# A change to a kernel

A Trainium2 kernel in raw Bass. Each change is traced through the code before it is run; then its result is given, and at the end why.

## The kernel

This version passes the check below. Parts that the changes do not touch are left out, as marked.

~~~python
from contextlib import ExitStack
import concourse.bass as bass
from concourse import mybir
F32 = mybir.dt.float32
F16 = mybir.dt.float16
I32 = mybir.dt.int32
ALU = mybir.AluOpType
ACT = mybir.ActivationFunctionType
AX_X = mybir.AxisListType.X
P = 128
# ... lines 11 to 16 stand in the diff
FAR = 1 << 20
LNC = 7
def gnn_ffn_kernel(nc, x, src, dst, gnn_W, gnn_b, Wr, br, W1, b1, g1, be1, m1, v1,
                   W2, b2, g2, be2, m2, v2, Wo, bo, out):
    N, D = x.shape
    E = src.shape[0]
    NE, _, H = W1.shape
    T = 125
    assert N % (2 * T) == 0 and D == 2 * P and H == 2 * P
    PAIRS = N // (2 * T)
    KD = D // P
    KC = 2 * KD
    EB = BLK * P
    BLOCKS = -(-E // EB)
# ... lines 31 to 37 stand in the diff
    STEPS = COLS // LNC
    BQ = -(-BLOCKS // BLK)
    h_rows = nc.dram_tensor("h_rows", (N, 2 * D), F16, kind="Internal").ap()
    with ExitStack() as ctx:
        def sb(name, shape, dt=F32):
            return ctx.enter_context(nc.sbuf_tensor(name, shape, dt))
        def bank(name):
            return ctx.enter_context(nc.psum_tensor(name, [P, 512], F32))
        def sem(name):
# ... lines 47 to 58 stand in the diff
        bn_rows = sb("bn_rows", [NE * KD, 10, P])
        bn_root = sb("bn_root", [NE * KD, 2, P])
        bn_v = sb("bn_v", [NE * KD, 2, P])
        bn_a = sb("bn_a", [NE * KD, 2, P])
        bn_fold = sb("bn_fold", [NE * KD, 4, P])
        bn = sb("bn", [P, 4, NE * KD])
# ... lines 65 to 67 left out
        ident = sb("ident", [P, P])
# ... lines 69 to 79 left out
        xrow = sb("xrow", [T, 2, 2, D])
        cat = sb("cat", [T, 2, 2, D])
        tmp = sb("tmp", [T, 2, D])
        deg = sb("deg", [T, 2, 2])
        catT = sb("catT", [P, 2, KC * T])
        x1 = sb("x1", [T, 2, D])
        st = sb("st", [T, 2, 6])
        mv = sb("mv", [T, 2, 2])
        rs = sb("rs", [T, 2])
# ... lines 89 to 118 stand in the diff
        dst_f = w2_flat[:, CJ * P:2 * CJ * P].rearrange("p (j e) -> p j e", e=P)
        agg_ps = [bank("agg0"), bank("agg1")]
        small = bank("small")
        turn = bank("turn")
        up1 = bank("up1")
        up2 = bank("up2")
        down = [bank("down0"), bank("down1")]
        DEG, LOG, GT = 0, 8, 32
# ... lines 127 to 129 left out
        s_idx_turned = sem("s_idx_turned")
# ... lines 131 to 139 left out
        s_zero = sem("s_zero")
        s_small_w = sem("s_small_w")
        s_bnp = sem("s_bnp")
        s_bn_turned = sem("s_bn_turned")
# ... lines 144 to 154 stand in the diff
        s_h_hi = sem("s_h_hi")
        s_h_lo = sem("s_h_lo")
        s_h_out = [sem(f"s_h_out{i}") for i in range(2)]
# ... lines 158 to 161 left out
        s_dve_past = sem("s_dve_past")
        s_ready = sem("s_ready")
        s_slot_free = sem("s_slot_free")
# ... lines 165 to 171 stand in the diff
        s_catT = sem("s_catT")
# ... lines 173 to 179 stand in the diff
        s_gate = sem("s_gate")
# ... lines 181 to 192 stand in the diff
        BN_IN = [v1, v2, g1, g2, b1, b2, m1, m2, be1, be2]
        ROUNDS = -(-CJ // 4)
        H_OUT = [16 * (len(range(i, STEPS, 2)) + (1 if (STEPS - 1) % 2 == i else 0)) for i in range(2)]
        def store_h(sp, k):
            sp.wait_ge(s_h_hi, k + 1)
            sp.wait_ge(s_h_lo, k + 1)
            if k < STEPS - 1:
                sp.dma_start(h_rows[k * LNC * P:(k + 1) * LNC * P, :].rearrange("(c p) d -> p c d", p=P),
                             h_parts[k % 2]).then_inc(s_h_out[k % 2], 16)
            else:
                c = FULL - k * LNC
                sp.dma_start(h_rows[k * LNC * P:FULL * P, :].rearrange("(c p) d -> p c d", p=P),
                             h_parts[k % 2][:, 0:c, :]).then_inc(s_h_out[k % 2], 16)
                sp.dma_start(h_rows[FULL * P:N, :], h_parts[k % 2][0:N - FULL * P, c, :])\
                    .then_inc(s_h_out[k % 2], 16)
        @block.sync
        def _(sp):
            sp.sem_inc(s_idx_free, RING)
            sp.wait_ge(s_idx_clear, 2)
# ... lines 212 to 222 left out
            sp.wait_ge(s_first_clear, 1)
            whole = E // (EB * BLK)
            sp.dma_start(first_i[0:whole, :].rearrange("p (j o) -> p j o", o=1),
                         dst[0:whole * BLK * EB].rearrange("(p j e) -> p j e", j=BLK, e=EB)[:, :, 0:1],
                         allow_slow_non_contiguous=True).then_inc(s_first, 16)
# ... lines 228 to 262 stand in the diff
                    sp.sem_inc(s_ready, 1)
                    sp.sem_inc(s_idx_free, 1)
        @block.gpsimd
        def _(pool):
# ... lines 267 to 269 left out
            pool.memset(ident[:, :], 0.0).then_inc(s_clear, 1)
# ... lines 271 to 279 left out
            pool.memset(zeros[:, :], 0.0).then_inc(s_zero, 1)
            for k in range(STEPS):
                pool.wait_ge(s_h_hi, k + 1)
                pool.tensor_tensor(h_parts[k % 2][:, :, D:2 * D], h_f[k % 2], h_parts[k % 2][:, :, 0:D],
                                   ALU.subtract).then_inc(s_h_lo, 1)
            pool.wait_ge(s_idx_at, 2 * ROUNDS)
            for i in range(2):
                pool.wait_ge(s_h_out[i], H_OUT[i])
            with pool.Fori(0, SPINS) as i:
                for half in range(2):
# ... lines 290 to 293 left out
                    pool.tensor_copy(idx_now[:, at:at + RING // 2 * BLK],
                                     src_at[:, bass.ds(i * (RING * BLK) + at, RING // 2 * BLK)]).then_inc(s_idx_now, 1)
                    pool.wait_ge(s_idx_now, i * 2 + (half + 1))
                    for s in range(half * (RING // 2), (half + 1) * (RING // 2)):
                        pool.wait_ge(s_slot_free, i * RING + (s + 1))
                        pool.sem_inc(s_pool_past, 1)
                        for c in range(s * BLK, (s + 1) * BLK):
                            pool.indirect_dma_start(
                                ring[:, c, :], None, h_rows,
                                bass.IndirectOffsetOnAxis(ap=idx_now[:, c:c + 1], axis=0)).then_inc(s_landed[s], 16)
        @block.scalar
        def _(act):
            act.wait_ge(s_idx_in, 16 * 6)
            act.copy(src_f, src_rows).then_inc(s_idx_f, 1)
            act.copy(dst_f, dst_rows).then_inc(s_idx_f, 1)
            for n in range(2 * ROUNDS):
                j = n % ROUNDS * 4
                w = min(4, CJ - j) * P
                to = (src_at if n < ROUNDS else dst_at)[:, j * P:j * P + w]
                act.wait_ge(s_idx_turned, n + 1)
                act.copy(to, (up1 if n % 2 else up2)[:, 0:w]).then_inc(s_idx_at, 1)
            for k in range(STEPS):
                act.wait_ge(s_ln_nb, k + 1)
# ... lines 317 to 329 stand in the diff
                    .then_inc(s_wT, 1)
# ... lines 331 to 356 stand in the diff
                            act.activation(ex[:, j, :], lg[:, j, :], ACT.Exp, bias=nmx[:, j, :],
# ... lines 358 to 385 stand in the diff
            def link(ins):
                links[0] += 1
                ins.then_inc(s_d, 1)
                dve.wait_ge(s_d, links[0])
            def inverse_root(step, y, v, a, var, eps, scale):
                step(dve.tensor_scalar(v, var, eps, None, ALU.add))
                step(dve.tensor_scalar(a.bitcast(I32), v.bitcast(I32), 1, None, ALU.logical_shift_right))
                step(dve.tensor_scalar(y.bitcast(I32), a.bitcast(I32), -1.0, float(0x5F3759DF), ALU.mult, ALU.add))
                for n in range(3):
                    step(dve.tensor_tensor(a, y, y, ALU.mult))
                    step(dve.scalar_tensor_tensor(a, a, -0.5, v, ALU.mult, ALU.mult))
                    step(dve.scalar_tensor_tensor(y, a, 1.5, y, ALU.add, ALU.mult))
                if scale != 1.0:
                    step(dve.tensor_scalar(y, y, scale, None, ALU.mult))
            dve.wait_ge(s_first, 16 * (1 + BLOCKS % BLK))
            dve.wait_ge(s_const, 4)
            link(dve.tensor_copy(first_f[:, :], first_i[:, :]))
# ... lines 403 to 413 stand in the diff
                link(last)
                inverse_root(link, ln_up[:, k % 2, :], ln_v[:, :], ln_a[:, :], ln_mv[:, k % 2, :, 1], LN_EPS, UP)
                dve.scalar_tensor_tensor(ln_nb[:, k % 2, :], ln_mv[:, k % 2, :, 0], -1.0, ln_up[:, k % 2, :],
                                         ALU.mult, ALU.mult).then_inc(s_ln_nb, 1)
            def table():
                dve.wait_ge(s_count, 1)
                link(dve.memset(last_f[:, :], 0.0))
                link(dve.tensor_reduce(last_f[:, 1:TILES + 1],
                                       small[0:1, 0:TILES * BLK].rearrange("p (t j) -> p t j", j=BLK), AX_X, ALU.add))
                link(dve.tensor_scalar(last_f[:, :], last_f[:, :], 1.0, 0.0, ALU.subtract, ALU.max))
# ... lines 424 to 440 stand in the diff
            L0 = links[0]
            def one_hots(t):
                dve.sem_inc(s_dve_past, 1)
                b0 = dve.value_load(last_blk[0:1, bass.ds(t, 1)], min_val=0, max_val=BLOCKS - 1)
# ... lines 445 to 450 stand in the diff
                        node_row[:, :].unsqueeze(1).broadcast_to([P, BLK, P]), ALU.is_equal).then_inc(s_hot, 1)
# ... lines 452 to 526 stand in the diff
            pe.sem_inc(s_hot_free, HOT)
            pe.wait_ge(s_const, 4)
            pe.wait_ge(s_idx_f, 2)
            for n in range(2 * ROUNDS):
                j0 = n % ROUNDS * 4
                if n >= 2:
                    pe.wait_ge(s_idx_at, n - 1)
                for j in range(j0, min(j0 + 4, CJ)):
                    last = pe.transpose((up1 if n % 2 else up2)[:, (j - j0) * P:(j - j0 + 1) * P],
                                        (src_f if n < ROUNDS else dst_f)[:, j, :], ident[:, :])
                last.then_inc(s_idx_turned, 1)
# ... lines 538 to 540 left out
            pe.wait_ge(s_small_w, 16 * 15)
            for k in range(KC):
                for o in range(KD):
                    last = pe.transpose(down[k // 2][:, (k % 2 * KD + o) * P:(k % 2 * KD + o + 1) * P],
                                        w_raw[:, o, k * P:(k + 1) * P], ident[:, :])
                if k % 2:
                    last.then_inc(s_wT_turned, 1)
            pe.wait_ge(s_bnp, 1)
            for i in range(4):
                last = pe.transpose(turn[:, i * NE * KD:(i + 1) * NE * KD], bn_fold[:, i, :],
                                    ident[0:NE * KD, 0:NE * KD])
# ... lines 552 to 558 stand in the diff
                    r = ring[:, bass.ds(b % RING * BLK + c, 1), :].rearrange("p a b -> p (a b)")
                    m = pe.matmul(agg_ps[j][:, :], w, r, start=(first and c == 0), stop=False, skip_group_check=True)
                    if moved and c == 0:
                        m.then_inc(s_slot_free, 1)
                    last = pe.matmul(small[:, DEG + j:DEG + j + 1], w, ones16[:, :],
                                     start=(first and c == 0), stop=False, skip_group_check=True)
                last.then_inc(s_hot_free, 1)
            def tile_sum(g, j):
                t = g * 2 + j
                b0 = pe.value_load(last_blk[0:1, bass.ds(t, 1)], min_val=0, max_val=BLOCKS - 1)
                b1 = pe.value_load(last_blk[0:1, bass.ds(t + 1, 1)], min_val=0, max_val=BLOCKS - 1)
                add_block(b0, t, j, True, False)
                with pe.If(b0 < b1):
                    with pe.Fori(b0 + 1, b1 + 1) as b:
                        add_block(b, t, j, False, True)
# ... lines 574 to 663 stand in the diff
def kernel(**inputs):
    import numpy as _np
# ... lines 666 to 679 left out
~~~

## The check

Each version is built for the chip and then run in the instruction-level simulator with its race detector on. The run must end, and the outputs must be finite and agree with the reference within bounds. A version can fail by a data race, a semaphore race, a deadlock, NaN or inf, wrong values, a read of memory that it has not written, or a refusal by the build. The simulator fills memory that was never written with NaN and refuses most reads of bytes that still belong to an earlier tile.

## Change 1, to the kernel above

~~~diff
--- before.py
+++ after.py
@@ -11,6 +11,8 @@
 LN_EPS = 1e-5
 BN_EPS = 1e-3
 UP = 2048.0
+W_UP = 256.0
+H_UP = 16.0
 BLK = 4
 RING = 14
 HOT = 8
@@ -31,7 +33,7 @@
     SPINS = -(-BLOCKS // RING)
     CH = -(-E // P)
     CJ = -(-(SPINS * RING * BLK) // P)
-    TILES = 2 * PAIRS + 2
+    TILES = 2 * PAIRS
     FULL = N // P
     COLS = -(-N // P)
     assert COLS % LNC == 0
@@ -47,12 +49,13 @@
             return ctx.enter_context(nc.semaphore(name))
         ring = sb("ring", [P, RING * BLK, 2 * D], F16)
         hot = sb("hot", [P, HOT * BLK, P], F16)
-        w1 = sb("w1", [P, NE, KD, H])
-        w2 = sb("w2", [P, NE, KD, H])
-        wo = sb("wo", [P, NE, KD, D])
+        w1 = sb("w1", [P, NE, KD, 2, H], F16)
+        w2 = sb("w2", [P, NE, KD, 2, H], F16)
+        wo = sb("wo", [P, NE, KD, 2, D], F16)
         wT = sb("wT", [P, KC, D])
         w_raw = sb("w_raw", [P, KD, 2 * D])
-        wr = sb("wr", [P, KD, NE])
+        wr_f = sb("wr_f", [P, KD, NE])
+        wr = sb("wr", [P, 2, KD, NE], F16)
         bo_sb = sb("bo_sb", [NE, D])
         br_sb = sb("br_sb", [T, NE])
         gb_sb = sb("gb_sb", [T, D])
@@ -89,30 +92,35 @@
         rs_v = sb("rs_v", [T, 2])
         rs_a = sb("rs_a", [T, 2])
         xn = sb("xn", [T, 2, D])
-        xnT = sb("xnT", [P, KD, 2 * T])
+        xT = sb("xT", [P, 2, KD, 2 * T], F16)
         lg = sb("lg", [T, 2, NE])
         nmx = sb("nmx", [T, 2, 1])
         ex = sb("ex", [T, 2, NE])
         sm = sb("sm", [T, 2, 2])
         gate = sb("gate", [T, 2, NE])
         gateT = sb("gateT", [NE, 2 * T])
-        h1 = sb("h1", [P, 2, KD, 2 * T])
-        h2 = sb("h2", [P, 2, KD, 2 * T])
+        gate_down = sb("gate_down", [T, 2, NE])
+        z1 = sb("z1", [P, KD * D])
+        z2 = sb("z2", [P, KD * D])
+        h1 = sb("h1", [P, 2, 2, KD, 2 * T], F16)
+        h2 = sb("h2", [P, 2, 2, KD, 2 * T], F16)
         acc = sb("acc", [T, 2, 2, D])
         ring_f = ring[:, :, :].rearrange("p a b -> p (a b)").bitcast(F32)
         X_AT = LNC * D
-        x_in = [ring_f[:, i * X_AT:(i + 1) * X_AT].rearrange("p (c d) -> p c d", d=D) for i in range(3)]
-        h_f = [ring_f[:, (3 + i) * X_AT:(4 + i) * X_AT].rearrange("p (c d) -> p c d", d=D) for i in range(2)]
-        h_parts = [ring_f[:, (5 + i) * X_AT:(6 + i) * X_AT].bitcast(F16).rearrange("p (c d) -> p c d", d=2 * D)
+        XB = min(STEPS - 1, 6)
+        x_in = [ring_f[:, i * X_AT:(i + 1) * X_AT].rearrange("p (c d) -> p c d", d=D) for i in range(XB)]
+        h_parts = [ring_f[:, (XB + i) * X_AT:(XB + 1 + i) * X_AT].bitcast(F16).rearrange("p (c d) -> p c d", d=2 * D)
                    for i in range(2)]
+        w1_f = w1[:, :, :, :, :].rearrange("p a b c d -> p (a b c d)").bitcast(F32)
+        h_f = [w1_f[:, i * X_AT:(i + 1) * X_AT].rearrange("p (c d) -> p c d", d=D) for i in range(2)]
         ln_st = sb("ln_st", [P, 2, LNC, 6])
         ln_mv = sb("ln_mv", [P, 2, LNC, 2])
         ln_v = sb("ln_v", [P, LNC])
         ln_a = sb("ln_a", [P, LNC])
         ln_up = sb("ln_up", [P, 2, LNC])
         ln_nb = sb("ln_nb", [P, 2, LNC])
-        wo_flat = wo[:, :, :, :].rearrange("p a b c -> p (a b c)")
-        w2_flat = w2[:, :, :, :].rearrange("p a b c -> p (a b c)")
+        wo_flat = wo[:, :, :, :, :].rearrange("p a b c d -> p (a b c d)").bitcast(F32)
+        w2_flat = w2[:, :, :, :, :].rearrange("p a b c d -> p (a b c d)").bitcast(F32)
         src_rows = wo_flat[:, 0:CJ * P].bitcast(I32).rearrange("p (j e) -> p j e", e=P)
         dst_rows = wo_flat[:, CJ * P:2 * CJ * P].bitcast(I32).rearrange("p (j e) -> p j e", e=P)
         src_f = w2_flat[:, 0:CJ * P].rearrange("p (j e) -> p j e", e=P)
@@ -144,11 +152,12 @@
         s_bn = sem("s_bn")
         s_wT_turned = sem("s_wT_turned")
         s_wT = sem("s_wT")
-        s_w1 = sem("s_w1")
-        s_w2 = sem("s_w2")
-        s_wo = sem("s_wo")
+        s_w_in = [sem(f"s_w_in{i}") for i in range(2)]
+        s_w_hi = sem("s_w_hi")
+        s_w_lo = sem("s_w_lo")
+        s_wr = sem("s_wr")
         s_x_pad = sem("s_x_pad")
-        s_x_in = [sem(f"s_x_in{i}") for i in range(3)]
+        s_x_in = [sem(f"s_x_in{i}") for i in range(XB)]
         s_ln = sem("s_ln")
         s_ln_nb = sem("s_ln_nb")
         s_h_f = sem("s_h_f")
@@ -165,7 +174,7 @@
         s_hot = sem("s_hot")
         s_hot_free = sem("s_hot_free")
         s_agg = sem("s_agg")
-        s_rows_in = [sem(f"s_rows_in{i}") for i in range(2)]
+        s_moved = [sem(f"s_moved{i}") for i in range(2)]
         s_d = sem("s_d")
         s_cat = sem("s_cat")
         s_cat_turned = sem("s_cat_turned")
@@ -173,7 +182,8 @@
         s_y = sem("s_y")
         s_xn = sem("s_xn")
         s_xn_turned = sem("s_xn_turned")
-        s_xnT = sem("s_xnT")
+        s_x_hi = sem("s_x_hi")
+        s_x_lo = sem("s_x_lo")
         s_log = sem("s_log")
         s_lg = sem("s_lg")
         s_ex = sem("s_ex")
@@ -181,12 +191,15 @@
         s_gate_turned = sem("s_gate_turned")
         s_gateT = sem("s_gateT")
         s_up1 = sem("s_up1")
-        s_h1 = sem("s_h1")
+        s_z1 = sem("s_z1")
+        s_h1_hi = sem("s_h1_hi")
+        s_h1_lo = sem("s_h1_lo")
         s_up2 = sem("s_up2")
-        s_h2 = sem("s_h2")
+        s_z2 = sem("s_z2")
+        s_h2_hi = sem("s_h2_hi")
+        s_h2_lo = sem("s_h2_lo")
         s_down = sem("s_down")
         s_acc = sem("s_acc")
-        s_out = [sem(f"s_out{i}") for i in range(2)]
         block = ctx.enter_context(nc.Block())
         def feature_rows(a):
             return a.rearrange("e (o f) -> (e o) f", f=P)
@@ -228,35 +241,39 @@
             for b in range(whole * BLK, BLOCKS):
                 sp.dma_start(first_i[whole:whole + 1, b - whole * BLK:b - whole * BLK + 1],
                              dst[b * EB:b * EB + 1].rearrange("(p e) -> p e", p=1)).then_inc(s_first, 16)
-            for k in range(STEPS):
-                if k >= 3:
-                    sp.wait_ge(s_h_f, k - 2)
+            def load_x(k):
+                if k >= XB:
+                    sp.wait_ge(s_h_f, k - XB + 1)
                 if k < STEPS - 1:
-                    sp.dma_start(x_in[k % 3], x[k * LNC * P:(k + 1) * LNC * P, :].rearrange(
-                        "(c p) d -> p c d", p=P)).then_inc(s_x_in[k % 3], 16)
+                    sp.dma_start(x_in[k % XB], x[k * LNC * P:(k + 1) * LNC * P, :].rearrange(
+                        "(c p) d -> p c d", p=P)).then_inc(s_x_in[k % XB], 16)
                 else:
                     sp.wait_ge(s_x_pad, 1)
                     c = FULL - k * LNC
-                    sp.dma_start(x_in[k % 3][:, 0:c, :], x[k * LNC * P:FULL * P, :].rearrange(
-                        "(c p) d -> p c d", p=P)).then_inc(s_x_in[k % 3], 16)
-                    sp.dma_start(x_in[k % 3][0:N - FULL * P, c, :], x[FULL * P:N, :]).then_inc(s_x_in[k % 3], 16)
-                if k == 1:
-                    sp.dma_start(w_raw[:, :, :], gnn_W.rearrange("(o p) k -> p o k", p=P)).then_inc(s_small_w, 16)
-                    for i, a in enumerate(BN_IN):
-                        sp.dma_start(bn_rows[:, i, :], feature_rows(a)).then_inc(s_small_w, 16)
-                    sp.dma_start(wr[:, :, :], Wr.rearrange("(k p) e -> p k e", p=P)).then_inc(s_small_w, 16)
-                    sp.dma_start(bo_sb[:, :], bo).then_inc(s_small_w, 16)
-                    sp.dma_start(br_sb[:, :], br.rearrange("(a e) -> a e", a=1).broadcast_to([T, NE]))\
-                        .then_inc(s_small_w, 16)
-                    sp.dma_start(gb_sb[:, :], gnn_b.rearrange("(a e) -> a e", a=1).broadcast_to([T, D]))\
-                        .then_inc(s_small_w, 16)
-                if k >= 1:
-                    store_h(sp, k - 1)
-            store_h(sp, STEPS - 1)
-            sp.dma_start(w1[:, :, :, :], W1.rearrange("e (k p) h -> p e k h", p=P)).then_inc(s_w1, 16)
-            sp.wait_ge(s_idx_turned, 2 * ROUNDS)
-            sp.dma_start(w2[:, :, :, :], W2.rearrange("e (k p) h -> p e k h", p=P)).then_inc(s_w2, 16)
-            sp.dma_start(wo[:, :, :, :], Wo.rearrange("e (k p) h -> p e k h", p=P)).then_inc(s_wo, 16)
+                    sp.dma_start(x_in[k % XB][:, 0:c, :], x[k * LNC * P:FULL * P, :].rearrange(
+                        "(c p) d -> p c d", p=P)).then_inc(s_x_in[k % XB], 16)
+                    sp.dma_start(x_in[k % XB][0:N - FULL * P, c, :], x[FULL * P:N, :]).then_inc(s_x_in[k % XB], 16)
+            for k in range(XB):
+                load_x(k)
+            for k in range(XB, STEPS):
+                store_h(sp, k - XB)
+                load_x(k)
+            for k in range(STEPS - XB, STEPS):
+                store_h(sp, k)
+            sp.dma_start(w_raw[:, :, :], gnn_W.rearrange("(o p) k -> p o k", p=P)).then_inc(s_small_w, 16)
+            for i, a in enumerate(BN_IN):
+                sp.dma_start(bn_rows[:, i, :], feature_rows(a)).then_inc(s_small_w, 16)
+            sp.dma_start(wr_f[:, :, :], Wr.rearrange("(k p) e -> p k e", p=P)).then_inc(s_small_w, 16)
+            sp.dma_start(bo_sb[:, :], bo).then_inc(s_small_w, 16)
+            sp.dma_start(br_sb[:, :], br.rearrange("(a e) -> a e", a=1).broadcast_to([T, NE])).then_inc(s_small_w, 16)
+            sp.dma_start(gb_sb[:, :], gnn_b.rearrange("(a e) -> a e", a=1).broadcast_to([T, D]))\
+                .then_inc(s_small_w, 16)
+            for n in range(3 * NE):
+                if n >= 2:
+                    sp.wait_ge(s_w_lo, n - 1)
+                sp.dma_start((z1, z2)[n % 2][:, :].rearrange("p (k h) -> p k h", h=H),
+                             (W1, W2, Wo)[n // NE][n % NE].rearrange("(k p) h -> p k h", p=P))\
+                    .then_inc(s_w_in[n % 2], 16)
             with sp.Fori(0, SPINS) as i:
                 for s in range(RING):
                     sp.wait_ge(s_landed[s], i * (16 * BLK) + 16 * BLK)
@@ -317,13 +334,15 @@
                 if k >= 2:
                     act.wait_ge(s_h_lo, k - 1)
                 for c in range(LNC):
-                    last = act.activation(h_f[k % 2][:, c, :], x_in[k % 3][:, c, :], ACT.Identity,
+                    last = act.activation(h_f[k % 2][:, c, :], x_in[k % XB][:, c, :], ACT.Identity,
                                           bias=ln_nb[:, k % 2, c:c + 1], scale=ln_up[:, k % 2, c:c + 1])
                 last.then_inc(s_h_f, 1)
                 act.wait_ge(s_h_f, k + 1)
                 if k >= 2:
                     act.wait_ge(s_h_out[k % 2], 16 * (k // 2))
                 act.copy(h_parts[k % 2][:, :, 0:D], h_f[k % 2]).then_inc(s_h_hi, 1)
+            act.wait_ge(s_small_w, 16 * 15)
+            act.mul(wr[:, 0, :, :], wr_f[:, :, :], W_UP).then_inc(s_wr, 1)
             for i in range(2):
                 act.wait_ge(s_wT_turned, i + 1)
                 act.mul(wT[:, 2 * i:2 * i + 2, :].rearrange("p a b -> p (a b)"), down[i][:, :], 1.0 / UP)\
@@ -331,26 +350,41 @@
             act.wait_ge(s_bn_turned, 1)
             act.copy(bn[:, :, :].rearrange("p a b -> p (a b)"), turn[:, 0:4 * NE * KD]).then_inc(s_bn, 1)
             act.wait_ge(s_bn, 1)
+            act.wait_ge(s_h_lo, STEPS)
+            for n in range(3 * NE):
+                act.wait_ge(s_w_in[n % 2], 16 * (n // 2 + 1))
+                act.mul((w1, w2, wo)[n // NE][:, n % NE, :, 0, :],
+                        (z1, z2)[n % 2][:, :].rearrange("p (k h) -> p k h", h=H), W_UP).then_inc(s_w_hi, 1)
+            act.wait_ge(s_w_lo, 3 * NE)
             def load_rows(t0, half):
                 for a, b in ((hrow, h_rows), (xrow, x)):
                     for j in range(2):
-                        act.dma_start(a[:, half, j, :], b[bass.ds(t0 + j * T, T), :]).then_inc(s_rows_in[half], 16)
-            def pair(g, g2, half):
-                for j in range(2):
-                    act.wait_ge(s_cat_turned, g * 2 + (j + 1))
-                    act.copy(catT[:, j, :], turn[:, 0:KC * T]).then_inc(s_catT, 1)
-                act.wait_ge(s_xn_turned, g + 1)
-                act.copy(xnT[:, :, :].rearrange("p a b -> p (a b)"), turn[:, 0:KD * 2 * T]).then_inc(s_xnT, 1)
+                        act.dma_start(a[:, half, j, :], b[bass.ds(t0 + j * T, T), :]).then_inc(s_moved[half], 16)
+            def cat_copy(p, j):
+                act.wait_ge(s_cat_turned, p * 2 + (j + 1))
+                act.copy(catT[:, j, :], turn[:, 0:KC * T]).then_inc(s_catT, 1)
+            def x_high(p):
+                act.wait_ge(s_xn_turned, p + 1)
+                act.copy(xT[:, 0, :, :].rearrange("p a b -> p (a b)"), turn[:, 0:KD * 2 * T]).then_inc(s_x_hi, 1)
+            def layer(up, z, h, s_up, s_z, s_hi, s_lo, row, g, e, s_used, used):
+                act.wait_ge(s_up, g * NE + (e + 1))
+                if e >= 1:
+                    act.wait_ge(s_lo, g * NE + e)
+                for o in range(KD):
+                    f = e * KD + o
+                    last = act.activation(z[:, o * 2 * T:(o + 1) * 2 * T], up[:, o * 2 * T:(o + 1) * 2 * T], ACT.Relu,
+                                          bias=bn[:, 2 + row, f:f + 1], scale=bn[:, row, f:f + 1])
+                last.then_inc(s_z, 1)
+                act.wait_ge(s_z, g * NE + (e + 1))
+                if e >= 2:
+                    act.wait_ge(s_used, used)
+                act.copy(h[:, e % 2, 0, :, :].rearrange("p a b -> p (a b)"), z[:, 0:KD * 2 * T]).then_inc(s_hi, 1)
+            def experts(g, half, nxt):
                 for s in range(NE + 1):
+                    if nxt and s in (4, 5):
+                        cat_copy(g + 1, s - 4)
                     if s < NE:
-                        act.wait_ge(s_up1, g * NE + (s + 1))
-                        if s >= 2:
-                            act.wait_ge(s_up2, g * NE + (s - 1))
-                        for o in range(KD):
-                            f = s * KD + o
-                            last = act.activation(h1[:, s % 2, o, :], up1[:, o * 2 * T:(o + 1) * 2 * T], ACT.Relu,
-                                                  bias=bn[:, 2, f:f + 1], scale=bn[:, 0, f:f + 1])
-                        last.then_inc(s_h1, 1)
+                        layer(up1, z1, h1, s_up1, s_z1, s_h1_hi, s_h1_lo, 0, g, s, s_up2, g * NE + (s - 1))
                     if s == 0:
                         for j in range(2):
                             act.wait_ge(s_lg, g * 2 + (j + 1))
@@ -358,28 +392,25 @@
                                            accum_out=sm[:, j, 0:1]).then_inc(s_ex, 1)
                     if s >= 1:
                         e = s - 1
-                        act.wait_ge(s_up2, g * NE + (e + 1))
-                        if e >= 2:
-                            act.wait_ge(s_down, g * (NE + 1) + e)
-                        for o in range(KD):
-                            f = e * KD + o
-                            last = act.activation(h2[:, e % 2, o, :], up2[:, o * 2 * T:(o + 1) * 2 * T], ACT.Relu,
-                                                  bias=bn[:, 3, f:f + 1], scale=bn[:, 1, f:f + 1])
-                        last.then_inc(s_h2, 1)
+                        layer(up2, z2, h2, s_up2, s_z2, s_h2_hi, s_h2_lo, 1, g, e, s_down, g * (NE + 1) + e)
+                if nxt:
+                    x_high(g + 1)
                 act.wait_ge(s_acc, (g + 1) * (2 * (NE + 1)))
                 for j in range(2):
-                    act.dma_start(out[bass.ds(g * (2 * T) + j * T, T), :], acc[:, half, j, :]).then_inc(s_out[half], 16)
+                    act.dma_start(out[bass.ds(g * (2 * T) + j * T, T), :], acc[:, half, j, :]).then_inc(s_moved[half], 16)
             for i in range(2):
                 act.wait_ge(s_h_out[i], H_OUT[i])
             load_rows(0, 0)
+            for j in range(2):
+                cat_copy(0, j)
+            x_high(0)
             with act.Fori(0, PAIRS // 2) as i:
                 for half in range(2):
-                    act.wait_ge(s_xn, (i * 2 + half) * 2)
                     load_rows(i * (4 * T) + (half + 1) * 2 * T, 1 - half)
-                    pair(i * 2 + half, i, half)
-            pair(PAIRS - 1, PAIRS // 2, 0)
+                    experts(i * 2 + half, half, True)
+            experts(PAIRS - 1, 0, False)
             for half in range(2):
-                act.wait_ge(s_out[half], 32 * len(range(half, PAIRS, 2)))
+                act.wait_ge(s_moved[half], 96 * len(range(half, PAIRS, 2)))
         @block.vector
         def _(dve):
             links = [0]
@@ -403,11 +434,11 @@
             dve.tensor_tensor(below[:, :, :], first_f[:, :].unsqueeze(1).broadcast_to([BQ, TILES, BLK]),
                               limit[:, :, :], ALU.is_lt).then_inc(s_below, 1)
             def stats(k):
-                dve.wait_ge(s_x_in[k % 3], 16 * (k // 3 + 1) + (16 if k == STEPS - 1 else 0))
+                dve.wait_ge(s_x_in[k % XB], 16 * (k // XB + 1) + (16 if k == STEPS - 1 else 0))
                 if k >= 2:
                     dve.wait_ge(s_h_f, k - 1)
                 for c in range(LNC):
-                    last = dve.bn_stats(ln_st[:, k % 2, c, :], x_in[k % 3][:, c, :])
+                    last = dve.bn_stats(ln_st[:, k % 2, c, :], x_in[k % XB][:, c, :])
                 link(last)
                 for c in range(LNC):
                     last = dve.bn_aggr(ln_mv[:, k % 2, c, :], ln_st[:, k % 2, c, :])
@@ -424,17 +455,28 @@
                 dve.tensor_copy(last_blk[:, :], last_f[:, :]).then_inc(s_tab, 1)
             for k in range(STEPS):
                 if k == STEPS - 1:
-                    dve.wait_ge(s_h_f, STEPS - 3)
-                    dve.memset(x_in[k % 3][:, LNC - 1, :], 0.0).then_inc(s_x_pad, 1)
+                    dve.wait_ge(s_h_f, STEPS - XB)
+                    dve.memset(x_in[k % XB][:, LNC - 1, :], 0.0).then_inc(s_x_pad, 1)
                 stats(k)
                 if k == 2:
                     table()
             dve.wait_ge(s_small_w, 16 * 15)
+            dve.wait_ge(s_wr, 1)
+            link(dve.scalar_tensor_tensor(wr[:, 1, :, :], wr_f[:, :, :], W_UP, wr[:, 0, :, :], ALU.mult, ALU.subtract))
             inverse_root(link, bn_root[:, :, :], bn_v[:, :, :], bn_a[:, :, :], bn_rows[:, 0:2, :], BN_EPS, 1.0)
             link(dve.tensor_tensor(bn_fold[:, 0:2, :], bn_root[:, :, :], bn_rows[:, 2:4, :], ALU.mult))
             link(dve.tensor_tensor(bn_v[:, :, :], bn_rows[:, 4:6, :], bn_rows[:, 6:8, :], ALU.subtract))
             link(dve.tensor_tensor(bn_a[:, :, :], bn_v[:, :, :], bn_fold[:, 0:2, :], ALU.mult))
-            dve.tensor_tensor(bn_fold[:, 2:4, :], bn_a[:, :, :], bn_rows[:, 8:10, :], ALU.add).then_inc(s_bnp, 1)
+            link(dve.tensor_tensor(bn_v[:, :, :], bn_a[:, :, :], bn_rows[:, 8:10, :], ALU.add))
+            dve.tensor_scalar(bn_fold[:, 2:4, :], bn_v[:, :, :], H_UP, None, ALU.mult)
+            link(dve.tensor_scalar(bn_fold[:, 0, :], bn_fold[:, 0, :], H_UP / (W_UP * UP), None, ALU.mult))
+            dve.tensor_scalar(bn_fold[:, 1, :], bn_fold[:, 1, :], 1.0 / W_UP, None, ALU.mult).then_inc(s_bnp, 1)
+            dve.wait_ge(s_h_lo, STEPS)
+            for n in range(3 * NE):
+                dve.wait_ge(s_w_hi, n + 1)
+                w = (w1, w2, wo)[n // NE][:, n % NE, :, :, :]
+                dve.scalar_tensor_tensor(w[:, :, 1, :], (z1, z2)[n % 2][:, :].rearrange("p (k h) -> p k h", h=H), W_UP,
+                                         w[:, :, 0, :], ALU.mult, ALU.subtract).then_inc(s_w_lo, 1)
             dve.wait_ge(s_idx_at, 2 * ROUNDS)
             dve.wait_ge(s_tab, 1)
             dve.wait_ge(s_node, 1)
@@ -445,6 +487,7 @@
                 b1 = dve.value_load(last_blk[0:1, bass.ds(t + 1, 1)], min_val=0, max_val=BLOCKS - 1)
                 with dve.Fori(b0, b1 + 1) as b:
                     dve.wait_ge(s_hot_free, b + t + 1)
+                    dve.wait_ge(s_ready, b + 1)
                     dve.tensor_tensor(
                         hot[:, bass.ds((b + t) % HOT * BLK, BLK), :],
                         dst_at[:, bass.ds(b * BLK, BLK)].unsqueeze(2).broadcast_to([P, BLK, P]),
@@ -452,75 +495,100 @@
                 dve.wait_ge(s_hot, b1 + t + 1)
                 dve.tensor_scalar(node_row[:, :], node_row[:, :], float(T), None, ALU.add).then_inc(s_node, 1)
                 dve.wait_ge(s_node, t + 2)
-            LINKS = 4 + 1 + 3 * 2 + 12 + 4
+            LINKS = 6 + 4 + 1 + 3 * 2 + 13
             n = [0]
             def follow(g, ins):
                 n[0] += 1
                 ins.then_inc(s_d, 1)
                 dve.wait_ge(s_d, g * LINKS + (L0 + n[0]))
-            def means(g, g2, half):
-                n[0] = 0
-                dve.wait_ge(s_rows_in[half], g2 * 64 + 64)
-                dve.wait_ge(s_cat_turned, g * 2)
+            def means(g, p, u, half):
+                dve.wait_ge(s_moved[half], u * 96 + 64)
                 for j in range(2):
                     dve.tensor_tensor(cat[:, j, 0, :], hrow[:, half, j, 0:D], hrow[:, half, j, D:2 * D], ALU.add)
-                dve.wait_ge(s_agg, g * 2 + 2)
+                dve.wait_ge(s_agg, p * 2 + 2)
                 follow(g, dve.tensor_scalar(deg[:, :, 0], small[0:T, DEG:DEG + 2], 1.0, None, ALU.max))
                 follow(g, dve.reciprocal(deg[:, :, 1], deg[:, :, 0]))
                 for j in range(2):
                     follow(g, dve.tensor_scalar(tmp[:, j, :], agg_ps[j][0:T, 0:D], deg[:, j, 1:2], None, ALU.mult))
                     dve.scalar_tensor_tensor(cat[:, j, 1, :], agg_ps[j][0:T, D:2 * D], deg[:, j, 1:2], tmp[:, j, :],
                                              ALU.mult, ALU.add).then_inc(s_cat, 1)
-            def pair(g, g2, half):
+            def norm(g, p, half):
+                follow(g, dve.tensor_tensor(tmp[:, :, :], xrow[:, half, :, :],
+                                            gb_sb[:, :].unsqueeze(1).broadcast_to([T, 2, D]), ALU.add))
                 for j in range(2):
-                    if j == 0:
-                        follow(g, dve.tensor_tensor(tmp[:, :, :], xrow[:, half, :, :],
-                                                 gb_sb[:, :].unsqueeze(1).broadcast_to([T, 2, D]), ALU.add))
-                    dve.wait_ge(s_y, g * 2 + (j + 1))
-                    follow(g, dve.tensor_tensor(x1[:, j, :], down[j][0:T, 0:D], tmp[:, j, :], ALU.add))
+                    dve.wait_ge(s_y, p * 2 + (j + 1))
+                    follow(g, dve.tensor_tensor(x1[:, j, :], agg_ps[j][0:T, 0:D], tmp[:, j, :], ALU.add))
                     follow(g, dve.bn_stats(st[:, j, :], x1[:, j, :]))
                     dve.sem_inc(s_dve_past, 1)
                     follow(g, dve.bn_aggr(mv[:, j, :], st[:, j, :]))
-                inverse_root(lambda ins: follow(g, ins), rs[:, :], rs_v[:, :], rs_a[:, :], mv[:, :, 1], LN_EPS, 1.0)
+                inverse_root(lambda ins: follow(g, ins), rs[:, :], rs_v[:, :], rs_a[:, :], mv[:, :, 1], LN_EPS, UP)
                 for j in range(2):
                     dve.tensor_scalar(xn[:, j, :], x1[:, j, :], mv[:, j, 0:1], rs[:, j:j + 1], ALU.subtract, ALU.mult)\
                         .then_inc(s_xn, 1)
-                dve.wait_ge(s_log, g + 1)
-                for j in range(2):
-                    follow(g, dve.tensor_tensor(lg[:, j, :], small[0:T, LOG + j * NE:LOG + (j + 1) * NE], br_sb[:, :], ALU.add))
-                    dve.tensor_reduce(nmx[:, j, :], lg[:, j, :], AX_X, ALU.max, negate=True).then_inc(s_lg, 1)
-                for j in range(2):
-                    dve.wait_ge(s_ex, g * 2 + (j + 1))
-                    follow(g, dve.reciprocal(sm[:, j, 1:2], sm[:, j, 0:1]))
-                    dve.tensor_scalar(gate[:, j, :], ex[:, j, :], sm[:, j, 1:2], None, ALU.mult).then_inc(s_gate, 1)
-                dve.wait_ge(s_gate, (g + 1) * 2)
-                dve.wait_ge(s_gate_turned, g + 1)
-                dve.tensor_copy(gateT[:, :], small[0:NE, GT:GT + 2 * T]).then_inc(s_gateT, 1)
-                dve.wait_ge(s_out[half], g2 * 32)
-                dve.wait_ge(s_down, g * (NE + 1) + 1)
-                for j in range(2):
-                    dve.tensor_tensor(acc[:, half, j, :], down[1][0:T, j * D:(j + 1) * D], x1[:, j, :], ALU.add)\
-                        .then_inc(s_acc, 1)
-                for e in range(NE):
-                    dve.wait_ge(s_down, g * (NE + 1) + (e + 2))
-                    for j in range(2):
-                        dve.wait_ge(s_acc, g * (2 * (NE + 1)) + (2 * e + j + 1))
-                        dve.scalar_tensor_tensor(acc[:, half, j, :], down[e % 2][0:T, j * D:(j + 1) * D],
-                                                 gate[:, j, e:e + 1], acc[:, half, j, :], ALU.mult, ALU.add)\
-                            .then_inc(s_acc, 1)
-                assert n[0] == LINKS, n[0]
+            def x_low(p):
+                dve.wait_ge(s_x_hi, p + 1)
+                dve.tensor_tensor(xT[:, 1, :, :].rearrange("p a b -> p (a b)"), turn[:, 0:KD * 2 * T],
+                                  xT[:, 0, :, :].rearrange("p a b -> p (a b)"), ALU.subtract).then_inc(s_x_lo, 1)
+            def low(z, h, s_hi, s_lo, g, e):
+                dve.wait_ge(s_hi, g * NE + (e + 1))
+                dve.tensor_tensor(h[:, e % 2, 1, :, :].rearrange("p a b -> p (a b)"), z[:, 0:KD * 2 * T],
+                                  h[:, e % 2, 0, :, :].rearrange("p a b -> p (a b)"), ALU.subtract).then_inc(s_lo, 1)
+            def experts(g, half, u, nxt):
+                n[0] = 0
+                for s in range(NE + 2):
+                    if s < NE:
+                        low(z1, h1, s_h1_hi, s_h1_lo, g, s)
+                    if s == 0:
+                        dve.wait_ge(s_log, g + 1)
+                        for j in range(2):
+                            follow(g, dve.scalar_tensor_tensor(lg[:, j, :], small[0:T, LOG + j * NE:LOG + (j + 1) * NE],
+                                                               1.0 / (W_UP * UP), br_sb[:, :], ALU.mult, ALU.add))
+                            dve.tensor_reduce(nmx[:, j, :], lg[:, j, :], AX_X, ALU.max, negate=True).then_inc(s_lg, 1)
+                    if s == 1:
+                        for j in range(2):
+                            dve.wait_ge(s_ex, g * 2 + (j + 1))
+                            follow(g, dve.reciprocal(sm[:, j, 1:2], sm[:, j, 0:1]))
+                            dve.tensor_scalar(gate[:, j, :], ex[:, j, :], sm[:, j, 1:2], None, ALU.mult)\
+                                .then_inc(s_gate, 1)
+                            follow(g, dve.tensor_scalar(gate_down[:, j, :], ex[:, j, :], sm[:, j, 1:2],
+                                                        1.0 / (W_UP * H_UP), ALU.mult, ALU.mult))
+                    if 1 <= s <= NE:
+                        low(z2, h2, s_h2_hi, s_h2_lo, g, s - 1)
+                    if s == 1:
+                        dve.wait_ge(s_gate_turned, g + 1)
+                        dve.tensor_copy(gateT[:, :], small[0:NE, GT:GT + 2 * T]).then_inc(s_gateT, 1)
+                    if s == 2:
+                        dve.wait_ge(s_down, g * (NE + 1) + 1)
+                        for j in range(2):
+                            dve.tensor_tensor(acc[:, half, j, :], down[1][0:T, j * D:(j + 1) * D], x1[:, j, :], ALU.add)\
+                                .then_inc(s_acc, 1)
+                        if nxt:
+                            means(g, g + 1, u, 1 - half)
+                    if s >= 2:
+                        e = s - 2
+                        dve.wait_ge(s_down, g * (NE + 1) + (e + 2))
+                        for j in range(2):
+                            dve.wait_ge(s_acc, g * (2 * (NE + 1)) + (2 * e + j + 1))
+                            dve.scalar_tensor_tensor(acc[:, half, j, :], down[e % 2][0:T, j * D:(j + 1) * D],
+                                                     gate_down[:, j, e:e + 1], acc[:, half, j, :], ALU.mult, ALU.add)\
+                                .then_inc(s_acc, 1)
+                    if s == 6 and nxt:
+                        norm(g, g + 1, 1 - half)
+                if nxt:
+                    x_low(g + 1)
+                    assert n[0] == LINKS, n[0]
             one_hots(0)
             one_hots(1)
+            means(0, 0, 0, 0)
+            norm(0, 0, 0)
+            x_low(0)
+            L0 += n[0]
             with dve.Fori(0, PAIRS // 2) as i:
                 for half in range(2):
-                    means(i * 2 + half, i, half)
                     one_hots(i * 4 + (2 * half + 2))
                     one_hots(i * 4 + (2 * half + 3))
-                    pair(i * 2 + half, i, half)
-            means(PAIRS - 1, PAIRS // 2, 0)
-            one_hots(2 * PAIRS)
-            one_hots(2 * PAIRS + 1)
-            pair(PAIRS - 1, PAIRS // 2, 0)
+                    experts(i * 2 + half, half, i + half, True)
+            experts(PAIRS - 1, 0, None, False)
         @block.tensor
         def _(pe):
             pe.sem_inc(s_slot_free, RING)
@@ -552,7 +620,6 @@
             last.then_inc(s_bn_turned, 1)
             pe.wait_ge(s_tab, 1)
             def add_block(b, t, j, first, moved):
-                pe.wait_ge(s_ready, b + 1)
                 pe.wait_ge(s_hot, b + t + 1)
                 for c in range(BLK):
                     w = hot[:, bass.ds((b + t) % HOT * BLK + c, 1), :].rearrange("p a b -> p (a b)")
@@ -574,90 +641,106 @@
                 pe.matmul(agg_ps[j][:, 0:1], zeros[:, :], ones16[:, :], start=False, stop=True, skip_group_check=True)
                 pe.matmul(small[:, DEG + j:DEG + j + 1], zeros[:, :], ones16[:, :],
                           start=False, stop=True, skip_group_check=True).then_inc(s_agg, 1)
-            def turn_cat(g):
+            def turn_cat(p, j):
+                pe.wait_ge(s_cat, p * 2 + (j + 1))
+                if j == 1:
+                    pe.wait_ge(s_catT, p * 2 + 1)
+                for k in range(KC):
+                    last = pe.transpose(turn[:, k * T:(k + 1) * T], cat[:, j, k // KD, k % KD * P:(k % KD + 1) * P],
+                                        ident[0:T, 0:T])
+                last.then_inc(s_cat_turned, 1)
+            def graph_layer(p, j):
+                if j == 0:
+                    pe.wait_ge(s_cat, p * 2 + 2)
+                pe.wait_ge(s_catT, p * 2 + (j + 1))
+                for k in range(KC):
+                    last = pe.matmul(agg_ps[j][0:T, 0:D], catT[:, j, k * T:(k + 1) * T], wT[:, k, :],
+                                     start=(k == 0), stop=(k == KC - 1))
+                last.then_inc(s_y, 1)
+            def turn_x(p):
+                pe.wait_ge(s_xn, p * 2 + 2)
                 for j in range(2):
-                    pe.wait_ge(s_cat, g * 2 + (j + 1))
-                    if j == 0:
-                        pe.wait_ge(s_xnT, g)
-                    else:
-                        pe.wait_ge(s_catT, g * 2 + j)
-                    for k in range(KC):
-                        last = pe.transpose(turn[:, k * T:(k + 1) * T],
-                                            cat[:, j, k // KD, k % KD * P:(k % KD + 1) * P], ident[0:T, 0:T])
-                    last.then_inc(s_cat_turned, 1)
-                    pe.wait_ge(s_catT, g * 2 + (j + 1))
-                    if j == 0:
-                        pe.wait_ge(s_acc, g * (2 * (NE + 1)))
-                    for k in range(KC):
-                        last = pe.matmul(down[j][0:T, 0:D], catT[:, j, k * T:(k + 1) * T], wT[:, k, :],
-                                         start=(k == 0), stop=(k == KC - 1))
-                    last.then_inc(s_y, 1)
-            def pair(g):
-                for j in range(2):
-                    pe.wait_ge(s_xn, g * 2 + (j + 1))
                     for k in range(KD):
                         last = pe.transpose(turn[:, k * 2 * T + j * T:k * 2 * T + (j + 1) * T],
                                             xn[:, j, k * P:(k + 1) * P], ident[0:T, 0:T])
                 last.then_inc(s_xn_turned, 1)
-                pe.wait_ge(s_xnT, g + 1)
+            def product(to, pairs):
+                n = 3 * len(pairs)
+                i = 0
+                for w, m in pairs:
+                    for a, b in ((0, 0), (0, 1), (1, 0)):
+                        last = pe.matmul(to, w[a], m[b], start=(i == 0), stop=(i == n - 1))
+                        i += 1
+                return last
+            def experts(g, nxt):
+                pe.wait_ge(s_x_lo, g + 1)
                 for s in range(NE + 2):
                     if s < NE:
-                        pe.wait_ge(s_h1, g * NE + s)
+                        if s >= 1:
+                            pe.wait_ge(s_z1, g * NE + s)
                         for o in range(KD):
-                            for k in range(KD):
-                                last = pe.matmul(up1[:, o * 2 * T:(o + 1) * 2 * T], w1[:, s, k, o * P:(o + 1) * P],
-                                                 xnT[:, k, :], start=(k == 0), stop=(k == KD - 1))
+                            last = product(up1[:, o * 2 * T:(o + 1) * 2 * T],
+                                           [([w1[:, s, k, a, o * P:(o + 1) * P] for a in range(2)],
+                                             [xT[:, a, k, :] for a in range(2)]) for k in range(KD)])
                         last.then_inc(s_up1, 1)
                     if s == 0:
                         for j in range(2):
-                            for k in range(KD):
-                                last = pe.matmul(small[0:T, LOG + j * NE:LOG + (j + 1) * NE],
-                                                 xnT[:, k, j * T:(j + 1) * T], wr[:, k, :],
-                                                 start=(k == 0), stop=(k == KD - 1))
+                            last = product(small[0:T, LOG + j * NE:LOG + (j + 1) * NE],
+                                           [([xT[:, a, k, j * T:(j + 1) * T] for a in range(2)],
+                                             [wr[:, a, k, :] for a in range(2)]) for k in range(KD)])
                         last.then_inc(s_log, 1)
                     if 1 <= s <= NE:
                         e = s - 1
-                        pe.wait_ge(s_h1, g * NE + (e + 1))
-                        pe.wait_ge(s_h2, g * NE + e)
+                        pe.wait_ge(s_h1_lo, g * NE + (e + 1))
+                        if e >= 1:
+                            pe.wait_ge(s_z2, g * NE + e)
                         for o in range(KD):
-                            for k in range(KD):
-                                last = pe.matmul(up2[:, o * 2 * T:(o + 1) * 2 * T], w2[:, e, k, o * P:(o + 1) * P],
-                                                 h1[:, e % 2, k, :], start=(k == 0), stop=(k == KD - 1))
+                            last = product(up2[:, o * 2 * T:(o + 1) * 2 * T],
+                                           [([w2[:, e, k, a, o * P:(o + 1) * P] for a in range(2)],
+                                             [h1[:, e % 2, a, k, :] for a in range(2)]) for k in range(KD)])
                         last.then_inc(s_up2, 1)
                     if s == 1:
                         pe.wait_ge(s_gate, g * 2 + 2)
                         for j in range(2):
                             last = pe.transpose(small[0:NE, GT + j * T:GT + (j + 1) * T], gate[:, j, :], ident[0:T, 0:T])
                         last.then_inc(s_gate_turned, 1)
+                    if s == 2:
                         pe.wait_ge(s_gateT, g + 1)
                         for j in range(2):
                             last = pe.matmul(down[1][0:T, j * D:(j + 1) * D], gateT[:, j * T:(j + 1) * T], bo_sb[:, :],
                                              start=True, stop=True)
                         last.then_inc(s_down, 1)
+                    if nxt and s == NE + 1:
+                        turn_x(g + 1)
                     if s >= 2:
                         e = s - 2
-                        pe.wait_ge(s_h2, g * NE + (e + 1))
-                        pe.wait_ge(s_acc, g * (2 * (NE + 1)) + (2 * e))
-                        for j in range(2):
-                            for k in range(KD):
-                                last = pe.matmul(down[e % 2][0:T, j * D:(j + 1) * D], h2[:, e % 2, k, j * T:(j + 1) * T],
-                                                 wo[:, e, k, :], start=(k == 0), stop=(k == KD - 1))
+                        pe.wait_ge(s_h2_lo, g * NE + (e + 1))
+                        if e >= 1:
+                            pe.wait_ge(s_acc, g * (2 * (NE + 1)) + (2 * e))
+                        for j in range(2):
+                            last = product(down[e % 2][0:T, j * D:(j + 1) * D],
+                                           [([h2[:, e % 2, a, k, j * T:(j + 1) * T] for a in range(2)],
+                                             [wo[:, e, k, a, :] for a in range(2)]) for k in range(KD)])
                         last.then_inc(s_down, 1)
-            def sums(g):
+                    if nxt and s in (3, 4):
+                        turn_cat(g + 1, s - 3)
+                    if nxt and s in (4, 5):
+                        graph_layer(g + 1, s - 4)
+            pe.wait_ge(s_zero, 1)
+            for j in range(2):
+                tile_sum(0, j)
+            pe.wait_ge(s_wT, 2)
+            for j in range(2):
+                turn_cat(0, j)
+                graph_layer(0, j)
+            turn_x(0)
+            pe.wait_ge(s_bn, 1)
+            pe.wait_ge(s_w_lo, 3 * NE)
+            with pe.Fori(0, PAIRS - 1) as g:
                 for j in range(2):
-                    tile_sum(g, j)
-            pe.wait_ge(s_zero, 1)
-            sums(0)
-            pe.wait_ge(s_wT, 2)
-            pe.wait_ge(s_bn, 1)
-            pe.wait_ge(s_w1, 16)
-            pe.wait_ge(s_w2, 16)
-            pe.wait_ge(s_wo, 16)
-            with pe.Fori(0, PAIRS) as g:
-                turn_cat(g)
-                pe.wait_ge(s_gateT, g)
-                sums(g + 1)
-                pair(g)
+                    tile_sum(g + 1, j)
+                experts(g, True)
+            experts(PAIRS - 1, False)
 _INS = ['x', 'src', 'dst', 'L0_gnn_W', 'L0_gnn_b', 'L0_ffn_Wr', 'L0_ffn_br', 'L0_ffn_W1', 'L0_ffn_b1', 'L0_ffn_g1',
         'L0_ffn_be1', 'L0_ffn_m1', 'L0_ffn_v1', 'L0_ffn_W2', 'L0_ffn_b2', 'L0_ffn_g2', 'L0_ffn_be2', 'L0_ffn_m2',
         'L0_ffn_v2', 'L0_ffn_Wo', 'L0_ffn_bo']
~~~

### Trace

1. Hunks in order:
- Constants `W_UP`, `H_UP`; `TILES` loses 2.
- `w1`, `w2`, `wo`, `wr`, `xT`, `h1`, `h2` become fp16 high/low parts; `wr_f`, `gate_down`, `z1`, `z2` are new.
- `ring` is re-cut into `XB` x buffers and two `h_parts`; `h_f` moves into `w1`.
- Semaphores: `s_w_in`, `s_w_hi`, `s_w_lo`, `s_wr`, `s_moved`, `s_x_hi/lo`, `s_z1/2`, `s_h*_hi/lo`; `s_out`, `s_rows_in` go.
- sync: new load/store order, weights staged through `z1`/`z2`.
- scalar: weight highs, `cat_copy`, `x_high`, `layer`, `experts`.
- vector: weight lows, batch-norm scaling, `s_ready` wait, next pair's `means`/`norm` inside `experts`, `LINKS`.
- tensor: `graph_layer` writes `agg_ps`; turns and graph layers interleave; tile sums run a pair ahead.

2. Sizes. The column assertion, odd PAIRS and a last partial column fit N=6250: FULL=48, COLS=49, STEPS=7, PAIRS=25; NE=8 fits the `LOG`/`GT` offsets. These are inferences, as the inputs are not printed. XB=6. One buffer is 7·256·4=7168 bytes; (6+2)·7168=57344, exactly `ring` (14·4·512·2). `h_f` needs 14336 bytes of the 16384 in `w1`. Growth is about 4.3 KB, mainly z1 and z2; the full total cannot be formed.

3. Does the x prologue deadlock? sync loads 0..5, does `store_h(0)`, then `load_x(6)` waits `s_x_pad`. `store_h(1)` comes afterwards. Scalar at k=3 waits `s_h_out[1]`>=16, which needs `store_h(1)`. Vector reaches the pad only after `stats(5)`, which waits `s_h_f`>=4. Scalar increments `s_h_f` to 4 at k=3 before its `s_h_out` wait; its `s_h_lo`>=2 needs only steps 0 and 1. So `stats(5)` passes, `dve.wait_ge(s_h_f, STEPS - XB)` needs 1, the memset runs and sync moves. There is no slack, but it closes. `table()` at k=2 needs `s_count`; its producer is in left-out lines, but the printed tensor waits preceding them hang on `s_const` and on index work that scalar finishes before its LN loop.

4. Step 6 reuses `x_in[0]`. sync waits `s_h_f`>=1 and the pad; stats waits 16·2+16=48, and the DMAs give 16+32. The gather into `ring` waits both `H_OUT` totals, so every x and part reader has finished.

5. Weight staging. Load n waits `s_w_lo`>=n-1, covering load n-2 in the same z buffer. `s_w_in[n%2]` has one DMA in flight. Scalar waits `s_h_lo`>=7 before writing `w1`, so gpsimd has finished with `h_f`. The `w2` aliases are read by transposes whose `s_idx_turned` scalar already waited; the `wo` rows were read before `s_idx_f`, on which those transposes wait. `wr` high waits `s_small_w`, low waits `s_wr`, and tensor's `s_bnp` wait comes after the linked low.

6. Can `turn_cat(0, 0)` overwrite `turn` while scalar copies `bn`, now that `pe.wait_ge(s_bn, 1)` comes later? It waits `s_cat`; vector's `means` waits `s_moved[0]`>=64, whose DMAs scalar issues after `act.wait_ge(s_bn, 1)`. Closed.

7. `LINKS`: experts 2+4=6; means 4; norm 1+6+13 (3+9+1 with scale UP). Total 30, equal to 6+4+1+6+13. The prologue makes 24, added to `L0` before `experts` resets n. Every later wait is exact.

8. `s_moved`. Each pair gives 64 for loads and 32 for output on its half. At half=0, trip i, pair 2i+1 is the i-th on half 1, u=i; at half=1, pair 2i+2 is number i+1 on half 0. At `u*96+64` exactly that much has been issued, so the wait means all landed, including the output of the pair two back. This also protects `acc`, replacing `s_out`. Reloading `hrow`/`xrow` lacks the old `s_xn` wait, but scalar ended the preceding experts with `s_acc`>=18g, after vector's `norm` of that buffer's last user. Final waits are 96 per pair.

9. `agg_ps` now holds tile sums, then graph output. `graph_layer(p, 0)` waits `s_cat`>=2p+2, after both means reads. Does the next `tile_sum(g+1)` overwrite output before `norm(g)` reads it? No wait names it, but `pe.wait_ge(s_hot, b + t + 1)` for t=2g+2 needs a one-hot that vector issues only after `experts(g-1)` and its followed `x1` adds; for g=0 `norm(0)` precedes `one_hots(2)`. The same wait covers `small` DEG and bank use. Later starts on `small` clear bits but not data, as the Trainium skill's PSUM page says, and the DEG groups are closed before LOG starts.

10. `turn` in trip g: tensor waits `s_x_lo`>=g+1 first, so both readers of x are finished. `turn_cat` j=1 waits `s_catT`; `turn_x` follows `graph_layer(…,1)`, which waited for both. `xT` high is rewritten after `turn_x`, issued behind the last `up1` matmul; the TensorE page says MATMULs complete in order.

11. Banks at pair boundaries. `up1` at s=0 has no z wait, but the previous pair's `s_h1_lo` for e=7 was waited; `up2` likewise through `s_h2_lo`. `down[0]` at e=0 was last read for e=6: `s_gateT`>=g+1 comes from vector after it finished the previous experts. Within a pair `s_acc`>=18g+2e covers bias and e-2. h1 reuse uses `s_up2` count e-1, h2 uses `s_down` count e; z reuse uses `s_lo` count e.

12. Interleaving for deadlock. Tensor s=3 ends with turn 0, needing means from vector s=2, which needs only `s_down` bias and `s_agg`. Scalar s=4 starts with copy 0; tensor s=4 turn 1 needs it and had its inputs from scalar s=3. Scalar s=5 copies 1; tensor s=5 graph 1 needs it after `down` e=3, fed at scalar s=4. Vector norm at s=6 has `s_y`; tensor turns x at s=9 before the last down. Scalar `x_high` precedes its `s_acc` wait, vector `x_low` comes last. No cycle.

13. The `s_ready` wait moved to vector: tensor reaches `ring` through `s_hot` of the same b. Slots are freed per moved block as before. The loop covers tiles 2..49, `last_blk[50]` lies within `1:TILES+1`, and the final boundary clamps to the last block.

14. Values. up1 carries W_UP·UP; its fold H_UP/(W_UP·UP) and shift H_UP leave 16·h. up2 carries W_UP·H_UP, fold 1/W_UP. Down is undone by `gate_down`, logits by 1/(W_UP·UP). A 256-wide norm is at most about 16, times 2048 about 32700, under fp16's limit. Only low·low is dropped. Vector instructions here take at most one PSUM tensor input.

15. Forecast: no fault found. The riskiest new access is tensor's tile sum over `agg_ps` that norm has just read, closed by the `s_hot` wait; the tightest progress point is `s_h_f` reaching 4 in step 3. Remaining doubt lies in left-out lines and total space.

Verdict before the run: it passes the check (chance of passing: 87 in 100).

### Result

The version failed with a data race.

~~~text
RaceCondition: Single-core race (core 0)
WRITE(tmp) without proper synchronization with prior op READ(tmp) which is DVE instruction #337, but this WRITE is only synchronized with DVE instructions through #336.
Prior Instruction I-1747 : DVE TensorScalarPtr wait:S[s_d]>=131 out=[dt.float32@cat_set+768:[[1024, 125], [1, 256]]] in=[dt.float32@agg1_set+256:[[512, 125], [1, 256]], dt.float32@deg_set+3:[[4, 125], [1, 1]], dt.float32@tmp_set+256:[[512, 125], [1, 256]]] op0=AluOpType.mult reverse0=False op1=AluOpType.add reverse1=False apply_transpose=False is_tensor_scalar_addr=False is_scalar_tensor_tensor=True is_tensor_tensor_scan=False negate_second_output=False  update:S[s_cat]++1
Current Instruction I-1748 : DVE TensorTensor out=[dt.float32@tmp_set:[[512, 125], [1, 512]]] in=[dt.float32@xrow_set:[[1024, 125], [1, 512]], dt.float32@gb_sb_set:[[256, 125], [0, 2], [1, 256]]] op=AluOpType.add  update:S[s_d]++1
~~~

## Trying a fix

The prior instruction, DVE #337, is the j=1 `scalar_tensor_tensor` of `means`: it reads `tmp_set+256`, waits `s_d`>=131 and increments `s_cat`. The current write covers all of `tmp`: it is the first add of `norm`, and follows with no wait. The last `follow` of `means` covers only the `tmp` product, so synchronization ends at #336. The old kernel put `one_hots` between them, whose `s_node` waits covered the read. The change's prologue calls `norm(0, 0, 0)` directly after `means(0, 0, 0, 0)`. In the loop, `s_acc` waits between s=2 and s=6 cover it. A repair can wait for both reads: `s_cat`>=2p+2 does, without altering `LINKS`. Inside `norm`, it guards both callers. No second printed place showed this slip.

~~~diff
--- before.py
+++ after.py
@@ -514,4 +514,5 @@
                                              ALU.mult, ALU.add).then_inc(s_cat, 1)
             def norm(g, p, half):
+                dve.wait_ge(s_cat, p * 2 + 2)
                 follow(g, dve.tensor_tensor(tmp[:, :, :], xrow[:, half, :, :],
                                             gb_sb[:, :].unsqueeze(1).broadcast_to([T, 2, D]), ALU.add))
~~~

Each `means` gives two `s_cat` increments, so 2p+2 is exactly the count when `norm(p)` starts, and the next increment comes later on the same engine. No other engine is needed, so the wait cannot deadlock, and neither `s_d` nor space changes. The remaining risk is a later fault that this early stop hid, in the loop or in left-out lines; the printed same-engine reuses appear covered. Chance of passing: 84 in 100.

The patched version passed the check.

The run confirms the order that was missing and `s_cat`>=2p+2 as its supply; it was not made on a chip. The patch cures the fault and keeps the whole change. It adds only one order: the first add of `norm` comes after the last read in `means` has completed. In the loop the wait is redundant, since the `s_acc` waits already order that read, so one wait between the two prologue calls would also do.

## Why change 1 failed

The deciding rule is that issue order on DVE does not count as synchronization between a read and a later write; the message itself shows it. Before the change, waits on later DVE instructions, `s_hot` and `s_node` in `one_hots`, protected `tmp`. The Trainium skill's VectorE page reports stale data for a read after a write without a semaphore. The case here is a write after a read, and the run was in the simulator, so it does not show whether a chip would give wrong values.

The trace in hindsight. Step 7's counts are true, but it stopped short. Correct counts show only that each wait meets its own increment. They do not show that every instruction touching `tmp` is behind a wait. Step 9 followed `agg_ps` and `small` across `means` and `norm` but never asked about `tmp`, which both functions use. Step 15 then named the tile sum as the riskiest access. Step 12 says that `means` at vector s=2 needs only the bias's `s_down` and `s_agg`; it also waits for `s_moved`, whose loads scalar issues before its own `experts(g)`, so that wait closes no cycle.

The printed diff was enough. It takes `one_hots` out from between `means` and the code that overwrites `tmp`. Listing each DVE reader of `tmp` with the semaphore it raises shows a last reader that, in the prologue, nothing on DVE waits for before `norm` writes `tmp`; the patched version adds that wait.

A small correction to step 2: `z1`, `z2`, `wr_f`, `wr` and `gate_down` take 4096 + 64 + 64 + 64 = 4288 bytes, but the old `wr` already took 64. The growth is 4224 bytes before the smaller `TILES` buffers, about 4.2 KB and not 4.3.

To carry over. When a change makes two blocks on one engine adjacent, list each shared scratch buffer's last compute reader in the first block and find, before the second block's write, an explicit drain or the wait, direct or through another engine, on that reader's own semaphore or on a later compute instruction of that engine. Do the same for the first block's last compute writer before the second block reads the buffer. Check the prologue call separately from the loop, since the loop may have waits in between that the prologue lacks.
